# A change to a kernel

A Trainium2 kernel in raw Bass for eight cores. Each change is traced through the code before it is run; then its result is given, and at the end why.

## The inputs

From the reference program:

~~~python
kernel_name = 'mk_macaron_d1_jaxref_1024_28f417'
def setup_inputs(seed: int = 0):
    np.random.seed(seed)
    _w = jnp.asarray
    def _L0_attn_setup():
        import jax, jax.numpy as jnp
        import numpy as np
        D_MODEL = 1024
        NUM_HEADS = 16
        HEAD_DIM = D_MODEL // NUM_HEADS
        MAX_SEQ_LEN = 2048
        def _rope_tables(seq_len, head_dim):
            inv_freq = 1.0 / 10000.0 ** (jnp.arange(0, head_dim, 2, dtype=jnp.float32) / head_dim)
            pos = jnp.arange(seq_len, dtype=jnp.float32)
            freqs = jnp.einsum('i,j->ij', pos, inv_freq)
            return (jnp.cos(freqs), jnp.sin(freqs))
        def _apply_rope(x, cos_half, sin_half):
            x_even = x[..., ::2]
            x_odd = x[..., 1::2]
            rot_even = x_even * cos_half - x_odd * sin_half
            rot_odd = x_even * sin_half + x_odd * cos_half
            return jnp.stack([rot_even, rot_odd], axis=-1).reshape(x.shape)
        key = jax.random.key(seed)
        ks = jax.random.split(key, 9)
        B, S = (2, 2048)
        glorot = lambda k: jax.random.normal(k, (D_MODEL, D_MODEL), dtype=jnp.float32) * (1.0 / np.sqrt(D_MODEL))
        return {'x': jax.random.normal(ks[0], (B, S, D_MODEL), dtype=jnp.float32), 'wq': glorot(ks[1]), 'bq': jnp.zeros((D_MODEL,), jnp.float32), 'wk': glorot(ks[2]), 'bk': jnp.zeros((D_MODEL,), jnp.float32), 'wv': glorot(ks[3]), 'bv': jnp.zeros((D_MODEL,), jnp.float32), 'wo': glorot(ks[4]), 'bo': jnp.zeros((D_MODEL,), jnp.float32)}
    _L0_attn_in = _L0_attn_setup()
    def _L0_ffn_setup():
        import jax, jax.numpy as jnp
        import numpy as np
        NUM_EXPERTS = 8
        EXPERT_CAPACITY = 2.0
        DIM = 1024
        HIDDEN_DIM = 4096
        key = jax.random.key(seed)
        k_x, k_g, k_w1, k_w2 = jax.random.split(key, 4)
        n, t, d, f, e = (8, 1024, DIM, HIDDEN_DIM, NUM_EXPERTS)
        x = jax.random.normal(k_x, (n, t, d), dtype=jnp.float32)
        gate_w = jax.random.normal(k_g, (e, d), dtype=jnp.float32) * 0.02
        w1 = jax.random.normal(k_w1, (e, d, f), dtype=jnp.float32) * 0.02
        w2 = jax.random.normal(k_w2, (e, f, d), dtype=jnp.float32) * 0.02
        return {'x': x, 'gate_w': gate_w, 'w1': w1, 'w2': w2}
    _L0_ffn_in = _L0_ffn_setup()
    _d = {
        "L0_attn_x": _L0_attn_in["x"],
        "L0_attn_wq": _L0_attn_in["wq"],
        "L0_attn_bq": _L0_attn_in["bq"],
        "L0_attn_wk": _L0_attn_in["wk"],
        "L0_attn_bk": _L0_attn_in["bk"],
        "L0_attn_wv": _L0_attn_in["wv"],
        "L0_attn_bv": _L0_attn_in["bv"],
        "L0_attn_wo": _L0_attn_in["wo"],
        "L0_attn_bo": _L0_attn_in["bo"],
        "L0_ffn_gate_w": _L0_ffn_in["gate_w"],
        "L0_ffn_w1": _L0_ffn_in["w1"],
        "L0_ffn_w2": _L0_ffn_in["w2"],
    }
    _x0 = _d["L0_attn_x"]
    _d["L0_attn_x"] = jax.random.normal(jax.random.fold_in(jax.random.key(seed), 1), (8, 4096, 1024), dtype=_x0.dtype)
    del _x0
    return _d
~~~

## The kernel

This version passes the check below. Parts that the changes do not touch are left out, as marked.

~~~python
import numpy as np
from contextlib import ExitStack
from itertools import chain, count
import concourse.bass as bass
import concourse.mybir as mybir
from concourse.bass import IndirectOffsetOnAxis
from concourse.bass_utils import run_bass_kernel_spmd
F32 = mybir.dt.float32
BF16 = mybir.dt.bfloat16
U32 = mybir.dt.uint32
I32 = mybir.dt.int32
ALU = mybir.AluOpType
AF = mybir.ActivationFunctionType
AX = mybir.AxisListType.X
S_LEN, D, H, DH, E, FF = 4096, 1024, 16, 64, 8, 4096
NT = S_LEN // 128
# ... lines 17 to 19 left out
def host_consts():
# ... lines 21 to 30 left out
    for it in range(SEARCH):
# ... lines 32 to 34 left out
    tokval = np.zeros((128, NT, E, 2), np.float32)
    tokval[..., 0] = np.arange(NT)[None, :, None]
    tokval[..., 1] = np.arange(128)[:, None, None]
    c["tokval"] = tokval.reshape(128, NT * E * 2)
    c["sel4"] = np.repeat(np.eye(4, dtype=np.float32), 128, axis=1)
    c["eps"] = np.full((128, 1), 1e-5, np.float32)
# ... lines 41 to 46 left out
CONST_SPECS = {
    "ident": ([128, 128], F32, BF16), "identf": ([128, 128], F32, F32),
    "blk": ([128, 128], F32, BF16), "tri": ([128, 128], F32, BF16),
    "iota128": ([128, 128], F32, BF16), "iota8": ([128, 8], F32, BF16),
    "masks": ([128, 3 * SEARCH], U32, U32),
    "sel4": ([4, 512], F32, BF16), "eps": ([128, 1], F32, F32),
}
FFN_COUNTS = {
    "_ini": 128, "_tv": 16,
    "_ldx0": 128, "_ldx1": 128, "_ldx2": 128, "_ldx3": 128, "_xst0": 176, "_xst1": 176, "_xst2": 160,
    "_var": 32, "_sd": 32, "_xn": 32, "_trD": 32, "_trE": 32, "_gts": 32,
    "_sx": 1, "_ex": 1, "_pr": 1, "_prT": 1, "_cn": 15, "_ct": 15, "_rt": 1, "_of": 1, "_ps": 1, "_pT": 1,
    "_lA": 16, "_lM": 16, "_ls": 8, "_gat": 1024, "_xiD": 8, "_xiE": 8, "_xt": 896,
    "_hp": 256, "_gel": 256, "_yp": 128, "_yev": 128,
    "_sca0": 512, "_sca1": 512, "_sca2": 512, "_sca3": 512,
    "_w1l0": 352, "_w1l1": 352, "_w1l2": 336, "_w1l3": 336, "_w1l4": 336, "_w1l5": 336,
    "_w2A": 1024, "_w2B": 1024,
}
ATTN_SEMS = (
# ... lines 66 to 72 stand in the diff
    return 4 * (c + 1)
def first_step(gp):
    c, p = gp // 8, gp % 8
    return 16 * c * (c + 1) + p * pair_steps(c)
def stream(c):
    ca, co = c + 1, c - 1
    if c == 7:
        yield from (("apply", 22, 0), ("stats", 23, 0), ("pause", 0, 0), ("root", 23, 0), ("gate", 22, 0),
                    ("apply", 23, 0), ("pause", 0, 0), ("pause", 0, 0), ("gate", 23, 0))
    if c < 7:
        for j in range(4):
            t = {0: 4 * co - 2, 3: 4 * co}.get(j, -1)
            for part in range(6):
                if part == 0 and t >= 0:
                    yield "apply", t, 0
                yield "proj", 4 * ca + j, part
                if part == 0 and t >= 0:
                    yield "stats", t + 1, 0
                if part == 3 and t >= 0:
                    yield "root", t + 1, 0
                    yield "gate", t, 0
                if part == 5 and t >= 0:
                    yield "apply", t + 1, 0
                if j == 1 and part == 1 and co >= 1:
                    yield "gate", 4 * co - 1, 0
            if co >= 0 and j >= 2:
                t = 4 * co + 2 * (j - 2)
                yield "out", t, 0
                yield "out", t, 1
                yield "stats", t, 0
                yield "out", t + 1, 0
                yield "root", t, 0
# ... lines 105 to 125 stand in the diff
UNIT_TURN = [UNIT_BANK[:u].count(b) for u, b in enumerate(UNIT_BANK)]
def copies_on_scalar(c):
    return c <= 1
def sums_on_gpsimd(c):
    return c <= 0
PIECES = [sum(UNIT_PIECES.get(kind, 0) for kind, _i, _part in stream(c)) for c in range(8)]
AHEAD = [40, 40, 40, 40, 40, 40, 0, 0]
AHEAD_FIRST = 24
def fill_due(c, t):
    steps = 8 * pair_steps(c)
    first = sum(PIECES[:c]) + (AHEAD[c - 1] if c >= 1 else AHEAD_FIRST)
    last = sum(PIECES[:c + 1]) + AHEAD[c]
    begin = 3 * steps // 8 if c == 7 else 0
    length = steps - begin - (10 if c >= 6 else 0)
    early = 5 if c == 7 else 0
    if t < begin:
        return first + min(early, (t + 1) * early // (steps // 4))
    return first + max(early, min(last - first, early + (t + 1 - begin) * (last - first - early) // length))
# ... lines 144 to 147 left out
    for kind, i, part in stream(c):
# ... lines 149 to 154 left out
def build_program():
# ... lines 156 to 168 left out
    cdram["tokval"] = nc.dram_tensor("c_tokval", [128, NT * E * 2], F32, kind="ExternalInput").ap()
# ... lines 170 to 174 left out
    v_d = nc.dram_tensor("v_d", [8, 128, NT, 130], BF16, kind="Internal").ap()
# ... lines 176 to 178 left out
    def semaphores(stage, names):
        return {n: es.enter_context(nc.semaphore(stage + n)) for n in names}
    G = semaphores("", ("c_ld", "c_ldg", "wbf"))
    csb = {}
    for k, (sh, dt, sbdt) in CONST_SPECS.items():
        csb[k] = es.enter_context(nc.sbuf_tensor("s_" + k, sh, sbdt))
    csb["gateT"] = es.enter_context(nc.sbuf_tensor("s_gateT", [128, 64], BF16))
    def _(sync):
        for k, (sh, dt, sbdt) in CONST_SPECS.items():
            if sbdt == dt:
                sync.dma_start(out=csb[k][:], in_=cdram[k]).then_inc(G["c_ld"], 16)
    block.sync(_)
    def _(gp):
        for k, (sh, dt, sbdt) in CONST_SPECS.items():
            if sbdt != dt:
                gp.dma_start(out=csb[k][:], in_=cdram[k]).then_inc(G["c_ldg"], 16)
        gp.dma_start(out=csb["gateT"][:].rearrange("p (c e) -> p c e", c=8),
# ... lines 196 to 201 left out
    def emit_ffn(t, run, S, src, target, copy_in, fence, scored):
        ffn = ExitStack()
        sb = lambda name, sh, dt: ffn.enter_context(nc.sbuf_tensor(t + name, sh, dt))
# ... lines 205 to 225 left out
        vals4 = vals[:].rearrange("p (i e v) -> p i e v", i=NT, e=E)
        early = ExitStack()
        sbe = lambda name, sh, dt: early.enter_context(nc.sbuf_tensor(t + name, sh, dt))
# ... lines 229 to 231 left out
        bst = [sbe(f"_bst{i}", [128, 12], F32) for i in range(2)]
        mv = [sbe(f"_mv{i}", [128, 2], F32) for i in range(2)]
        sd = [sbe(f"_sd{i}", [128, 1], F32) for i in range(2)]
        rs = [sbe(f"_rs{i}", [128, 1], F32) for i in range(2)]
        mx = sbe("_mx", [128, NT], F32)
        sm = sbe("_sm", [128, NT], F32)
# ... lines 238 to 271 left out
        def _(sync):
            wait_stage(sync)
            for i in range(0 if scored else NT):
# ... lines 275 to 280 left out
            for k in range(NT if scored else NT - 4, NT):
# ... lines 282 to 295 left out
        def _(s):
            wait_stage(s)
            s.wait_ge(G["c_ld"], C_LD)
            for i in range(0 if scored else NT + 1):
                if i < NT:
                    s.wait_ge(S["_var"], at["_var"] + i + 1)
                    s.activation(out=sd[i % 2][:], in_=mv[i % 2][:, 1:2], func=AF.Sqrt, bias=csb["eps"][:]).then_inc(S["_sd"], 1)
# ... lines 303 to 309 left out
            s.activation(out=prob[:], in_=prob[:], func=AF.Exp).then_inc(S["_ex"], 1)
        block.scalar(_)
        def _(v):
# ... lines 313 to 318 left out
            for i in range(0 if scored else NT + 1):
                if i < NT:
                    v.wait_ge(S[f"_ldx{i % 4}"], at[f"_ldx{i % 4}"] + 16 * (i // 4 + 1))
                    v.bn_stats(out=bst[i % 2][:, 0:6], in_=xb[i % 4][:, 0:512])
                    v.bn_stats(out=bst[i % 2][:, 6:12], in_=xb[i % 4][:, 512:1024])
                    v.drain()
                    if i >= 2:
                        v.wait_ge(S["_sd"], at["_sd"] + i - 1)
                    v.bn_aggr(out=mv[i % 2][:], in_=bst[i % 2][:])
                    v.drain().then_inc(S["_var"], 1)
                if i >= 1:
                    k = i - 1
                    v.wait_ge(S["_sd"], at["_sd"] + k + 1)
                    v.reciprocal(out=rs[k % 2][:], in_=sd[k % 2][:])
# ... lines 333 to 336 left out
                    v.tensor_scalar(out=xnb[k % 3][:], in0=xb[k % 4][:], scalar1=mv[k % 2][:, 0:1], scalar2=rs[k % 2][:],
                                    op0=ALU.subtract, op1=ALU.mult)
                    v.drain().then_inc(S["_xn"], 1)
            if not scored:
                v.wait_ge(S["_gts"], at["_gts"] + NT)
# ... lines 342 to 345 left out
            v.tensor_tensor(out=pr3, in0=sc3, in1=mx[:].unsqueeze(2).to_broadcast([128, NT, E]), op=ALU.subtract)
# ... lines 347 to 350 left out
            v.reciprocal(out=mx[:], in_=sm[:])
            v.drain()
            v.tensor_tensor(out=pr3, in0=pr3, in1=mx[:].unsqueeze(2).to_broadcast([128, NT, E]), op=ALU.mult)
# ... lines 354 to 356 left out
            for it in range(SEARCH):
                told, tnew = thr[it % 2], thr[(it + 1) % 2]
                v.drain()
                v.tensor_tensor(out=cand[:], in0=told[:, 3:4].to_broadcast([128, 3]), in1=csb["masks"][:, 3 * it:3 * it + 3],
# ... lines 361 to 367 left out
                v.scalar_tensor_tensor(out=told[:].bitcast(F32)[:, 0:3], in0=count, scalar=CAP - 0.5, in1=cand[:].bitcast(F32),
                                       op0=ALU.is_ge, op1=ALU.mult)
# ... lines 370 to 379 left out
            v.tensor_scalar(out=low[:], in0=probT[:], scalar1=tau, scalar2=8192.0, op0=ALU.is_lt, op1=ALU.mult)
# ... lines 381 to 398 left out
            for m, r, c in ((gtm, sgt, 0), (eqm, seq, 2)):
                for hi in range(2):
                    half = slice(hi * 128, (hi + 1) * 128)
                    v.scalar_tensor_tensor(out=r[:, half], in0=r[:, half], scalar=ofc[:, c + hi:c + hi + 1], in1=m[:, half],
                                           op0=ALU.add, op1=ALU.mult)
# ... lines 404 to 409 left out
            v.tensor_copy(vals4[:, :, :, 0:2], tvs[:].rearrange("p (i e v) -> p i e v", i=NT, e=E))
            v.tensor_scalar(out=gp1[:], in0=prob[:], scalar1=0.5, scalar2=None, op0=ALU.mult)
# ... lines 412 to 437 left out
        def _(tn):
# ... lines 439 to 441 left out
            for i in range(0 if scored else NT + 1):
                if i < NT:
# ... lines 444 to 446 left out
                    for dc in range(8):
                        inst = tn.transpose(ln_tr[i % 2][:, dc * 128:(dc + 1) * 128], xnb[i % 3][:, dc * 128:(dc + 1) * 128], csb["ident"][:])
                    inst.then_inc(S["_trD"], 1)
                if i >= 1:
                    k = i - 1
                    tn.wait_ge(S["_trE"], at["_trE"] + k + 1)
                    for dc in range(8):
                        inst = tn.matmul(score[:, k * 8:(k + 1) * 8], xnT[k % 2][:, dc * 128:(dc + 1) * 128],
                                         csb["gateT"][:, dc * 8:(dc + 1) * 8], start=(dc == 0), stop=(dc == 7))
                    inst.then_inc(S["_gts"], 1)
            tn.wait_ge(S["_pr"], at["_pr"] + 1)
            for hi in range(2):
                inst = tn.transpose(tr_ps.ap()[:, hi * 128:(hi + 1) * 128], prob[:, hi * 128:(hi + 1) * 128], csb["identf"][:])
            inst.then_inc(S["_prT"], 1)
            for it in range(SEARCH):
                tn.wait_ge(S["_cn"], at["_cn"] + it + 1)
                tn.matmul(count, csb["blk"][:], cnt[:], start=True, stop=True).then_inc(S["_ct"], 1)
            tn.wait_ge(S["_rt"], at["_rt"] + 1)
            tn.matmul(offset[:, 0:4], csb["tri"][:], tot[:], start=True, stop=True)
            tn.matmul(offset[:, 4:8], csb["blk"][:], tot[:], start=True, stop=True).then_inc(S["_of"], 1)
            tn.wait_ge(S["_ps"], at["_ps"] + 1)
            for hi in range(2):
                inst = tn.transpose(tr_ps.ap()[:, hi * 128:(hi + 1) * 128], sgt[:, hi * 128:(hi + 1) * 128], csb["identf"][:])
            inst.then_inc(S["_pT"], 1)
        block.tensor(_)
        def _(gp):
# ... lines 473 to 476 left out
            def gather(e):
# ... lines 478 to 480 left out
                elif e >= 2:
# ... lines 482 to 485 left out
            def scatter(e, half, j):
                n = 16 * e + 8 * half + j
                gp.wait_ge(S["_yev"], at["_yev"] + n + 1)
                if half == 0 and j == 0:
# ... lines 490 to 492 left out
                    elif copy_in:
# ... lines 494 to 497 left out
            if not scored:
                gp.wait_ge(S["_xn"], at["_xn"] + NT)
# ... lines 500 to 504 left out
            for e in range(E):
                for m in range(10):
# ... lines 507 to 510 left out
                    elif m % 2 == 1:
# ... lines 512 to 519 left out
                for half in range(2):
                    for j in range(8):
# ... lines 522 to 524 left out
                        elif half == 0 and e >= 1 and j < 2:
# ... lines 526 to 528 left out
                        elif half == 1 and e + 1 < E:
                            load_w2(0, e + 1, j)
        block.gpsimd(_)
        def _(tn):
            def list_half(e, hf):
                tn.wait_ge(S["_lA"], at["_lA"] + 2 * e + hf + 1)
                for i16 in range(16):
                    i = 16 * hf + i16
                    inst = tn.matmul(listed, hotA[:, i16 * 128:(i16 + 1) * 128], hotB[:, i * 40:(i + 1) * 40], start=(i == 0), stop=(i == NT - 1))
                inst.then_inc(S["_lM"], 1)
            def turn(j):
                for dc in range(8):
                    inst = tn.transpose(xi_tr[j % 2][:, dc * 128:(dc + 1) * 128], xin_st[:, j * D + dc * 128:j * D + (dc + 1) * 128], csb["ident"][:])
# ... lines 542 to 592 left out
        def _(v):
            def make_list(e):
# ... lines 595 to 597 left out
                v.tensor_tensor(out=hot8[:].rearrange("p (i j) -> p i j", j=8), in0=je.to_broadcast([128, NT, 8]),
                                in1=csb["iota8"][:].unsqueeze(1).to_broadcast([128, NT, 8]), op=ALU.is_equal)
                v.drain()
                v.tensor_tensor(out=hotB[:].rearrange("p (i v j) -> p i v j", v=5, j=8),
                                in0=hot8[:].rearrange("p (i j) -> p i j", j=8).unsqueeze(2).to_broadcast([128, NT, 5, 8]),
                                in1=vals4[:, :, e, :].unsqueeze(3).to_broadcast([128, NT, 5, 8]), op=ALU.mult)
                for hf in range(2):
                    if hf == 1:
                        v.wait_ge(S["_lM"], at["_lM"] + 2 * e + 1)
                    v.tensor_tensor(out=hotA[:].rearrange("p (i q) -> p i q", q=128),
                                    in0=pe[:, 16 * hf:16 * hf + 16, :].to_broadcast([128, 16, 128]),
                                    in1=csb["iota128"][:].unsqueeze(1).to_broadcast([128, 16, 128]), op=ALU.is_equal)
# ... lines 610 to 613 left out
                v.scalar_tensor_tensor(out=idf[:], in0=lst[:, 0:8], scalar=128.0, in1=lst[:, 8:16], op0=ALU.mult, op1=ALU.add)
# ... lines 615 to 621 left out
                v.tensor_scalar(out=i2[:, :, 0], in0=idf[:], scalar1=2.0, scalar2=None, op0=ALU.mult)
                v.tensor_scalar(out=i2[:, :, 1], in0=idf[:], scalar1=2.0, scalar2=1.0, op0=ALU.mult, op1=ALU.add)
# ... lines 624 to 626 left out
            for e in range(E):
                if e + 1 < E:
                    make_list(e + 1)
                for half in range(2):
                    for j in range(8):
# ... lines 632 to 635 left out
                        v.tensor_scalar(out=ysb[n % 4][:], in0=y_ps[j % 2].ap()[:], scalar1=gts[e % 2][:, j:j + 1], scalar2=None,
                                        op0=ALU.mult).then_inc(S["_yev"], 1)
# ... lines 638 to 640 left out
    def emit_attn(t, fence, weights_free):
        att = ExitStack()
        sb = lambda name, sh, dt: att.enter_context(nc.sbuf_tensor(t + name, sh, dt))
        ps = lambda name, sh, dt: att.enter_context(nc.psum_tensor(t + name, sh, dt))
        S = semaphores(t, ATTN_SEMS)
# ... lines 646 to 648 left out
        w_sb = {m: sb("_" + m, [128, 8 * D], BF16) for m in ("wq", "wk", "wv", "wo")}
        brow = sb("_brow", [4, D], BF16)
        kbuf = [sb(f"_kb{i}", [128, S_LEN], BF16) for i in range(2)]
        vbuf = [sb(f"_vb{i}", [128, NT * 130], BF16) for i in range(2)]
# ... lines 653 to 659 left out
        cosb = [sb(f"_cos{i}", [128, 2 * 32], F32) for i in range(2)]
        sinb = [sb(f"_sin{i}", [128, 2 * 32], F32) for i in range(2)]
        nsin = sb("_nsin", [128, 32], F32)
        x2t = [sb(f"_x2t{i}", [128, D], F32) for i in range(2)]
        t1 = [sb("_t1", [128, 512], F32)[:], x2t[0][:, 0:512]]
        t2 = [sb("_t2", [128, 512], F32)[:], x2t[0][:, 512:1024]]
        qkb = [[sb(f"_rot{m}{i}", [128, D], BF16) for i in range(2)] for m in "qk"]
        P = [sb(f"_P{i}", [128, 1024], BF16) for i in range(NP)]
        oU = [sb(f"_oU{i}", [65, 512], F32) for i in range(4)]
        bc = sb("_bcr", [64, 1024], F32)
        R = [sb(f"_R{i}", [128, 8], F32) for i in range(2)]
        Rr = [sb(f"_Rr{i}", [128, 8], F32) for i in range(2)]
        xn2 = sb("_xn2", [128, D], BF16)
        xnT2 = sb("_xnT2", [128, D], BF16)
        bst = sb("_bst", [128, 12], F32)
        mv = sb("_mv", [128, 2], F32)
        nw = sb("_nw", [128, 5], F32)
        mv2 = sb("_mv2", [128, 2], F32)
# ... lines 678 to 683 stand in the diff
        o_ps = [ps(f"_o{i}", [128, 512], F32) for i in range(2)]
        ax_ps = [ps(f"_ax{i}", [128, 512], F32) for i in range(2)]
        banks = [ax_ps[0].ap(), ax_ps[1].ap()] + [s_ps[i // 2].ap()[:, i % 2 * 512:i % 2 * 512 + 512] for i in range(4)]
        def axf(u):
            return banks[UNIT_BANK[u]]
        def bank_free(u):
            return S[f"_axE{UNIT_BANK[u]}"]
        def load_kv(eng, gp):
            c, p, b = gp // 8, gp % 8, gp % 2
            if gp >= 2:
                eng.wait_ge(S["_pv"], first_step(gp - 1))
            if p == 0:
                for par in range(2):
                    eng.wait_ge(S[f"_ks{par}"], 32 * (c + 1))
                    eng.wait_ge(S[f"_vs{par}"], 32 * (c + 1))
            keys = 512 * (c + 1)
            eng.dma_start(out=kbuf[b][:, 0:keys], in_=kT_d[p][:, 0:keys]).then_inc(S[f"_kl{b}"], 16)
            eng.dma_start(out=vbuf[b][:, 0:4 * (c + 1) * 130], in_=v_d[p][:, 0:4 * (c + 1), :].rearrange("p t v -> p (t v)")).then_inc(S[f"_vl{b}"], 16)
        def _(sync):
# ... lines 703 to 707 left out
            def load_x(i):
                if i < NT:
# ... lines 710 to 712 left out
            def load_angles(k):
                if k < 16:
                    if k >= 2:
                        sync.wait_ge(S["_rp"], 8 * (k - 1))
# ... lines 717 to 723 left out
            def turn_x(i):
                if i < NT:
# ... lines 726 to 729 left out
            def turn_q(i):
                ca, j = i // 4, i % 4
                sync.wait_ge(S["_rp"], 4 * i + 2)
# ... lines 733 to 736 left out
            def turn_k(i):
                sync.wait_ge(S["_rp"], 4 * i + 4)
# ... lines 739 to 745 left out
            def load_x1(i):
                if i < 2:
                    sync.wait_ge(S["_rp"], 32)
                elif i in (28, 29, 30):
                    sync.wait_ge(S["_xn"], NT)
                else:
                    before = i - 2 if i < 28 else 26
                    sync.wait_ge(S["_n2"], before + 1)
                    sync.wait_ge(S[f"_xs{before % 2}"], 16 * (before // 2 + 1))
                sync.dma_start(out=x2s[i][:], in_=x_res[i * 128:(i + 1) * 128, :]).then_inc(S[x1_loaded[i][0]], 16)
            def store_x2(i):
                sync.wait_ge(S["_x2v"], 2 * (i + 1))
                sync.dma_start(out=out[i * 128:(i + 1) * 128, :], in_=x2s[i][:]).then_inc(S[f"_xs{i % 2}"], 16)
            def turn_x2(i):
                sync.wait_ge(S["_n2"], i + 1)
                if i < 28:
                    sync.wait_ge(S["_gs"], i)
                elif i < 30:
# ... lines 764 to 770 stand in the diff
                    for i in (28, 29, 30):
                        load_x1(i)
                for kind, i, part in stream(c):
                    if kind == "proj":
                        if part == 0:
                            load_x(i + 3)
                            turn_x(i + 1)
                            if i % 4 >= 1:
                                store_v(i - 1)
                                store_k(i - 1)
                            if i % 2 == 1:
                                load_angles(i // 2 + 1)
                            if i in (8, 9):
                                load_x1(i - 8)
                        for p in range(9):
                            if (part, p) == (2, 4):
                                turn_q(i)
                            if (part, p) == (4, 6):
                                turn_k(i)
                            yield
                    elif kind == "out":
                        for p in range(9):
                            if i % 4 == 2 and (part, p) == (0, 5) and c < 7:
                                store_v(4 * c + 7)
                                store_k(4 * c + 7)
# ... lines 796 to 802 stand in the diff
                        elif i == 26:
                            load_x1(31)
                    elif kind in ("gate", "pause"):
                        yield
                if c < 1:
                    store_v(4 * c + 7)
                    store_k(4 * c + 7)
            def sums_out(gp):
                b = gp % 2
                for h in range(2):
                    sync.wait_ge(S["_oE"], 2 * gp + h + 1)
                    sync.dma_start(out=R[b][:, 4 * h:4 * h + 4], in_=oU[2 * b + h][64:65, :]).then_inc(S[f"_rS{b}"], 16)
            def shares_out(gp):
                sync.wait_ge(S["_rc"], gp + 1)
                sync.dma_start(out=rl_d[gp % 2].rearrange("h (p j) -> p h j", j=4),
                               in_=Rr[gp % 2][:].rearrange("p (h j) -> p h j", h=2)).then_inc(S[f"_rd{gp % 2}"], 16)
            def shares_back(gp):
                sync.wait_ge(S[f"_rd{gp % 2}"], 16 * (gp // 2 + 1))
# ... lines 821 to 832 left out
                    gp = 8 * c + p
                    for k in range(pair_steps(c)):
                        if k == 0 and gp >= 2:
                            shares_back(gp - 2)
                        if k == 1 and p < 7 and c == 7:
                            load_kv(sync, gp + 1)
                        if k == 2 and gp >= 1:
                            sums_out(gp - 1)
                        due = fill_due(c, p * pair_steps(c) + k) + 1
                        for done in range(done + 1, due + 1):
                            next(pieces, None)
                        if p == 7 and c < 7 and k == max(2, keys_ready(c) - 7 * pair_steps(c)):
                            load_kv(sync, gp + 1)
                        if k == pair_steps(c) - 1 and gp >= 1:
                            shares_out(gp - 1)
            for _x in pieces:
                pass
            shares_back(62)
# ... lines 851 to 856 stand in the diff
        def _(gp_):
            wait_stage(gp_)
            for r, m in enumerate(("bq", "bk", "bv", "bo")):
                gp_.dma_start(out=brow[r:r + 1, :], in_=bqkvo[m]).then_inc(S["_bl"], 16)
            zero = gp_.to_reg(0.0)
            def fill(c):
                for kind, i, part in stream(c):
                    for _p in range(8):
                        yield
                    m, half = part // 2, part % 2
                    if m < 2:
                        r = 4 * i + part
                        gp_.wait_ge(S["_rt"], r + 1)
                        if i >= 2 and half == 0:
                            gp_.wait_ge(S[f"_{'qk'[m]}t{i % 2}"], 16 * (i // 2))
                        gp_.tensor_tensor(out=qkb[m][i % 2][:, half * 512:(half + 1) * 512], in0=t1[r % 2], in1=t2[r % 2],
                                          op=ALU.add).then_inc(S["_rp"], 1)
                    yield
# ... lines 875 to 894 left out
        def _(s):
            wait_stage(s)
            units = count()
            def fill(c):
                for kind, i, part in stream(c):
# ... lines 900 to 911 left out
                    elif kind == "gate":
                        next(units)
                        yield
            s.wait_ge(S["_vone"], 1)
            for _x in fill(-1):
                pass
            pieces, done = chain.from_iterable(fill(c) for c in range(8) if copies_on_scalar(c)), 0
            for c in range(8):
                for p in range(8):
                    gp = 8 * c + p
                    for k in range(pair_steps(c)):
                        g = first_step(gp) + k
                        q0 = 128 * k if k < 4 else 0
                        s.wait_ge(S["_qk"], g + 1)
                        if g >= NP:
                            s.wait_ge(S["_pv"], g - NP + 1)
                        s.activation(out=P[g % NP][:].rearrange("p (h q) -> p h q", h=2)[:, :, q0:512],
                                     in_=s_ps[g % 2].ap().rearrange("p (h q) -> p h q", h=2)[:, :, q0:512],
                                     func=AF.Exp, scale=0.125).then_inc(S["_ex"], 1)
                        if k == 2 and p < 7 and c < 7:
                            load_kv(s, gp + 1)
# ... lines 933 to 938 stand in the diff
            units = count()
            def project(i, m, half):
                u = next(units)
                if UNIT_TURN[u] > 0:
                    tn.wait_ge(bank_free(u), UNIT_TURN[u])
                if i == 0 and half == 0:
                    tn.wait_ge(S["_" + m], 16)
                    tn.wait_ge(S["_bl"], 64)
                for dc in range(8):
                    tn.matmul(axf(u), xnT[i % 2][:, dc * 128:(dc + 1) * 128],
                              w_sb[m][:, dc * D + half * 512:dc * D + half * 512 + 512], start=(dc == 0), stop=False)
                    yield
                r = ("wq", "wk", "wv").index(m)
                tn.matmul(axf(u), csb["sel4"][:, r * 128:(r + 1) * 128], brow[:, half * 512:(half + 1) * 512],
                          start=False, stop=True).then_inc(S["_axD"], 1)
                yield
            def out_project(co, j, half):
                u = next(units)
                tn.wait_ge(bank_free(u), UNIT_TURN[u])
                if co == 0:
                    tn.wait_ge(S["_wo"], 16)
                for p in range(8):
                    tn.wait_ge(S["_nm"], 8 * co + p + 1)
                    tn.matmul(axf(u), OT[co % 2][:, p * 512 + j * 128:p * 512 + (j + 1) * 128],
                              w_sb["wo"][:, p * D + half * 512:p * D + half * 512 + 512], start=(p == 0), stop=False)
                    yield
                tn.matmul(axf(u), csb["sel4"][:, 3 * 128:4 * 128], brow[:, half * 512:(half + 1) * 512],
                          start=False, stop=True).then_inc(S["_axD"], 1)
                yield
# ... lines 968 to 974 stand in the diff
                inst.then_inc(S["_axD"], 1)
                yield
            def fill(c):
                for kind, i, part in stream(c):
                    if kind == "proj":
                        if part == 0:
                            tn.wait_ge(S[f"_xt{i % 2}"], 16 * (i // 2 + 1))
                        yield from project(i, ("wq", "wk", "wv")[part // 2], part % 2)
                    elif kind == "out":
                        yield from out_project(i // 4, i % 4, part)
                    elif kind == "gate":
                        yield from gate(i)
                    elif kind == "pause":
                        yield
            def score(gp, k):
                c, p = gp // 8, gp % 8
                g = first_step(gp) + k
# ... lines 992 to 1030 left out
            for c in range(8):
                for p in range(8):
                    gp = 8 * c + p
                    for k in range(pair_steps(c)):
# ... lines 1035 to 1037 left out
                        elif k == 3:
                            weigh(gp, 0)
                        elif k < 2 and gp >= 1:
# ... lines 1041 to 1053 left out
        def _(v):
            wait_stage(v)
            units = count()
            def ln_stats(i):
                if i < NT:
                    v.wait_ge(S[f"_xl{i % 3}"], 16 * (i // 3 + 1))
                    v.bn_stats(out=bst[:, 0:6], in_=xb[i % 3][:, 0:512])
                    v.bn_stats(out=bst[:, 6:12], in_=xb[i % 3][:, 512:1024])
                    v.drain()
                    v.bn_aggr(out=mv[:], in_=bst[:])
                    v.drain()
            def root(mean_var, work):
                ve, half_ve, y, z, w = (work[:, k:k + 1] for k in range(5))
                v.tensor_scalar(out=ve, in0=mean_var[:, 1:2], scalar1=1e-5, scalar2=None, op0=ALU.add)
                v.drain()
                v.tensor_scalar(out=z.bitcast(I32), in0=ve.bitcast(I32), scalar1=1, scalar2=None, op0=ALU.logical_shift_right)
                v.tensor_scalar(out=half_ve, in0=ve, scalar1=-0.5, scalar2=None, op0=ALU.mult)
                v.drain()
                v.tensor_scalar(out=y.bitcast(I32), in0=z.bitcast(I32), scalar1=-1.0, scalar2=float(0x5f3759df), op0=ALU.mult, op1=ALU.add)
                for _r in range(3):
                    v.drain()
                    v.tensor_scalar(out=w, in0=y, scalar1=y, scalar2=half_ve, op0=ALU.mult, op1=ALU.mult)
                    v.drain()
                    v.tensor_scalar(out=y, in0=w, scalar1=1.5, scalar2=y, op0=ALU.add, op1=ALU.mult)
                v.drain()
            def ln_root(i):
                if i < NT:
                    root(mv, nw)
            def ln_apply(i):
                if i < NT:
                    if i >= 2:
                        v.wait_ge(S[f"_xt{i % 2}"], 16 * (i // 2))
                    v.tensor_scalar(out=xnb[i % 2][:], in0=xb[i % 3][:], scalar1=mv[:, 0:1], scalar2=nw[:, 2:3],
                                    op0=ALU.subtract, op1=ALU.mult).then_inc(S["_xn"], 1)
            def rotate(c, u, i, m, half):
                k, j = i // 2, i % 2
                if half == 0 and m == 0:
# ... lines 1091 to 1093 left out
                    v.tensor_scalar(out=nsin[:], in0=sinb[k % 2][:, j * 32:(j + 1) * 32], scalar1=-1.0, scalar2=None, op0=ALU.mult)
# ... lines 1095 to 1101 left out
                if sums_on_gpsimd(c) and r >= 2:
                    v.wait_ge(S["_rp"], r - 1)
                elif not sums_on_gpsimd(c) and r == 32:
                    v.wait_ge(S["_rp"], 32)
                v.wait_ge(S["_axD"], u + 1)
                v.tensor_tensor(out=t1[n].rearrange("p (h f) -> p h f", f=32), in0=axf(u).rearrange("p (h f) -> p h f", f=32),
                                in1=cos.to_broadcast([128, 16, 32]), op=ALU.mult)
                v.tensor_tensor(out=b[:, :, 0, :], in0=a[:, :, 1, :], in1=nsin[:].unsqueeze(1).to_broadcast([128, 8, 32]), op=ALU.mult)
                v.tensor_tensor(out=b[:, :, 1, :], in0=a[:, :, 0, :], in1=sin.to_broadcast([128, 8, 32]), op=ALU.mult).then_inc(bank_free(u), 1)
                v.drain().then_inc(S["_rt"], 1)
                if not sums_on_gpsimd(c):
                    if half == 0:
                        v.wait_ge(S[f"_{'qk'[m]}t{i % 2}"], 16 * (i // 2))
                    v.tensor_tensor(out=qkb[m][i % 2][:, half * 512:(half + 1) * 512], in0=t1[n], in1=t2[n],
                                    op=ALU.add).then_inc(S["_rp"], 1)
            def add_residual(i, half):
                u = next(units)
                v.wait_ge(S["_axD"], u + 1)
                if half == 0:
                    v.wait_ge(S[x1_loaded[i][0]], x1_loaded[i][1])
                x2 = x2s[i][:, half * 512:(half + 1) * 512]
# ... lines 1123 to 1141 stand in the diff
                v.tensor_copy(scores[:, i * 8:(i + 1) * 8], axf(u)[:, 0:8]).then_inc(bank_free(u), 1)
                v.drain().then_inc(S["_gs"], 1)
            def fill(c):
                for kind, i, part in stream(c):
                    if kind == "proj":
                        for _p in range(8):
                            yield
                        u = next(units)
                        if part < 4:
                            rotate(c, u, i, part // 2, part % 2)
                        elif not copies_on_scalar(c):
                            v.wait_ge(S["_axD"], u + 1)
                            v.wait_ge(S[f"_vs{i % 2}"], 16 * (i // 2))
                            v.tensor_copy(vst[i % 2][:].rearrange("p (h f) -> p h f", f=65)[:, 8 * (part - 4):8 * (part - 4) + 8, 0:64],
                                          axf(u).rearrange("p (h f) -> p h f", f=64)).then_inc(bank_free(u), 1)
                            v.drain().then_inc(S["_vr"], 1)
                        if part == 1:
                            ln_stats(i + 2)
                        elif part == 2:
                            ln_root(i + 2)
                        elif part == 4:
                            ln_apply(i + 2)
                        yield
                    elif kind == "out":
                        for _p in range(8):
                            yield
                        add_residual(i, part)
                        yield
                    elif kind == "stats":
                        ln2_stats(i)
                    elif kind == "root":
# ... lines 1173 to 1178 stand in the diff
                    elif kind == "pause":
                        yield
            def take(gp):
                v.wait_ge(S["_pv"], first_step(gp) + pair_steps(gp // 8))
                for h in range(2):
                    v.tensor_copy(oU[2 * (gp % 2) + h][:], o_ps[h].ap()[0:65, :]).then_inc(S["_oE"], 1)
            def invert(gp):
                v.wait_ge(S[f"_rS{gp % 2}"], 32 * (gp // 2 + 1))
                v.reciprocal(out=Rr[gp % 2][:], in_=R[gp % 2][:]).then_inc(S["_rc"], 1)
            def share(gp):
                c, p = gp // 8, gp % 8
                v.wait_ge(S["_bc"], 16 * (gp + 1))
                v.drain()
                for h in range(2):
                    inst = v.tensor_tensor(out=OT[c % 2][64 * h:64 * h + 64, p * 512:(p + 1) * 512], in0=oU[2 * (gp % 2) + h][0:64, :],
                                           in1=bc[:, h * 512:(h + 1) * 512], op=ALU.mult)
                inst.then_inc(S["_nm"], 1)
            for i in range(2):
# ... lines 1197 to 1205 left out
            pieces, done = chain.from_iterable(fill(c) for c in range(8)), 0
            for c in range(8):
                for p in range(8):
                    gp = 8 * c + p
                    for k in range(pair_steps(c)):
                        if k == 1 and gp >= 1:
                            take(gp - 1)
                        due = fill_due(c, p * pair_steps(c) + k)
                        for done in range(done + 1, due + 1):
                            next(pieces, None)
                        if k == pair_steps(c) - 1:
                            if gp >= 2:
                                share(gp - 2)
                                v.drain()
                            if gp >= 1:
                                invert(gp - 1)
            for _x in pieces:
# ... lines 1223 to 1230 stand in the diff
        block.vector(_)
        att.close()
        return [(S["_xs0"], 256), (S["_xs1"], 256), (S["_ns0"], 256), (S["_ns1"], 256), (S["_gs"], NT)]
    ffn_sems = semaphores("f", FFN_COUNTS)
    done1 = emit_ffn("a", 0, ffn_sems, x_in, x_res, True, [], False)
    done2 = emit_attn("c", done1, (ffn_sems["_yp"], 16 * E - 8))
    done3 = emit_ffn("b", 1, ffn_sems, out, out, False, done2, True)
    def _(sync):
        for sem, value in done3:
            sync.wait_ge(sem, value)
    block.sync(_)
    es.close()
    return nc
def make_in_maps(L0_attn_x, L0_attn_wq, L0_attn_bq, L0_attn_wk, L0_attn_bk,
                 L0_attn_wv, L0_attn_bv, L0_attn_wo, L0_attn_bo,
                 L0_ffn_gate_w, L0_ffn_w1, L0_ffn_w2):
    consts = host_consts()
# ... lines 1248 to 1275 left out
~~~

## The check

Each version is built for the chip and then run in the instruction-level simulator with its race detector on. The run must end, and the outputs must be finite and agree with the reference within bounds. A version can fail by a data race, a semaphore race, a deadlock, NaN or inf, wrong values, a read of memory that it has not written, or a refusal by the build. The simulator fills memory that was never written with NaN and refuses most reads of bytes that still belong to an earlier tile. The race detector takes semaphore waits and drains, with what follows from them, as order. Queue order serves between TensorE's matmuls and transposes, except in the row-tile case below; on another engine it does not order a compute instruction's write after an earlier compute instruction's read, whatever the distance. It also counts as data races, when nothing orders them, two engines on one PSUM bank and 32-partition quadrant, reads included; two matmuls from different row tiles of one tiling mode into one bank and quadrant; and two Pool instructions in which different Q7 cores both read or both write the same 16 partitions, the cores being counted from each operand's start partition. A wait on an engine's compute instruction covers its earlier compute instructions. Most reads of SBUF or PSUM bytes last written under another tensor's name are refused, padding included.

## Change 1, to the kernel above

~~~diff
--- before.py
+++ after.py
@@ -66,7 +66,7 @@
     "_wq", "_wk", "_wv", "_wo", "_bl", "_xl0", "_xl1", "_xl2", "_cs0", "_cs1", "_xn", "_axD",
     "_axE0", "_axE1", "_axE2", "_axE3", "_axE4", "_axE5", "_rt", "_vone", "_rp", "_vr", "_xt0", "_xt1", "_qt0", "_qt1", "_kt0", "_kt1", "_ks0", "_ks1", "_vs0", "_vs1", "_kl0", "_kl1", "_vl0", "_vl1",
     "_qk", "_ex", "_pv", "_mk", "_oE", "_rS0", "_rS1", "_rc", "_rd0", "_rd1", "_bc", "_nm",
-    "_xr0", "_xr1", "_x2v", "_xs0", "_xs1", "_n2", "_ns0", "_ns1", "_nt0", "_nt1", "_gs",
+    "_xr0", "_xr1", "_x2v", "_xs0", "_xs1", "_n2", "_ns0", "_ns1", "_nt0", "_nt1", "_gs", "_st", "_sd", "_rb",
 )
 NP = 4
 def pair_steps(c):
@@ -105,21 +105,28 @@
                 if j == 3:
                     yield "gate", t - 1, 0
                 yield "out", t + 1, 1
-    else:
-        for t in range(4 * co, 4 * co + 4):
+    elif c == 7:
+        for t in range(24, 28):
             yield "out", t, 0
-            if t > 4 * co:
-                yield "root", t - 1, 0
-                yield "apply", t - 1, 0
-            elif c == 8:
+            if t > 24:
                 yield "root", t - 1, 0
                 yield "apply", t - 1, 0
             yield "out", t, 1
             yield "stats", t, 0
-            if t > 4 * co or c == 8:
+            if t > 24:
                 yield "gate", t - 1, 0
-    if c == 8:
-        yield from (("root", 31, 0), ("apply", 31, 0), ("gate", 31, 0))
+    else:
+        for t in range(28, 32):
+            yield "out", t, 0
+            if t > 28:
+                yield "norm", t - 1, 0
+            yield "out", t, 1
+            yield "stats", t, 0
+            if t == 28:
+                yield "gate", 27, 0
+        yield "norm", 31, 0
+        for t in range(28, 32):
+            yield "gate", t, 0
 UNIT_PIECES = {"proj": 9, "out": 9, "gate": 1, "pause": 1}
 UNITS = [event for c in range(-1, 9) for event in stream(c) if event[0] in ("proj", "out", "gate")]
 UNIT_BANK = [u % 6 if u < 24 else u % 2 for u in range(len(UNITS))]
@@ -678,6 +685,8 @@
         nw2 = sb("_nw2", [128, 5], F32)
         x2s = [x2t[i % 2] for i in range(28)] + [xb[0], xb[1], xb[2], x2t[0]]
         x1_loaded = [(f"_xr{i % 2}", 16 * (i // 2 + 1)) for i in range(28)] + [("_xl0", 192), ("_xl1", 192), ("_xl2", 176), ("_xr0", 240)]
+        late = t1[0]
+        x2_turned = [(f"_nt{i % 2}", 16 * (i // 2 + 1)) for i in range(30)] + [("_xt0", 272), ("_xt1", 272)]
         xn2s = [xn2] * 28 + [xnb[0], xnb[1], qkb[0][0], qkb[0][1]]
         xnT2s = [xnT2] * 28 + [xnT[0], xnT[1], kst[0], kst[1]]
         s_ps = [ps(f"_s{i}", [128, 1024], F32) for i in range(2)]
@@ -764,7 +773,7 @@
                     sync.wait_ge(S["_axD"], units_through(NT - 1))
                 else:
                     sync.wait_ge(S[f"_ks{i % 2}"], 256)
-                sync.dma_start_transpose(out=xnT2s[i][:].rearrange("p (c s) -> p c s", c=8), in_=xn2s[i][:]).then_inc(S[f"_nt{i % 2}"], 16)
+                sync.dma_start_transpose(out=xnT2s[i][:].rearrange("p (c s) -> p c s", c=8), in_=xn2s[i][:]).then_inc(S[x2_turned[i][0]], 16)
                 sync.dma_start(out=xn_sp[i * 128:(i + 1) * 128, :], in_=xn2s[i][:]).then_inc(S[f"_ns{i % 2}"], 16)
             def fill(c):
                 if c == 7:
@@ -796,7 +805,7 @@
                             yield
                         if part == 1:
                             store_x2(i)
-                    elif kind == "apply":
+                    elif kind in ("apply", "norm"):
                         turn_x2(i)
                         if i + 2 < 28:
                             load_x1(i + 2)
@@ -851,6 +860,7 @@
             sums_out(63)
             shares_out(63)
             shares_back(63)
+            turn_x2(27)
             for _x in fill(8):
                 pass
         block.sync(_)
@@ -933,6 +943,19 @@
                         due = fill_due(c, p * pair_steps(c) + k)
                         for done in range(done + 1, due + 1):
                             next(pieces, None)
+            s.wait_ge(S["_rp"], 4 * NT)
+            s.activation(out=late[:, 20:21], in_=csb["eps"][:], func=AF.Sqrt)
+            for k in range(5):
+                if k < 4:
+                    s.wait_ge(S["_st"], k + 1)
+                    s.activation(out=late[:, 8 + k:9 + k], in_=late[:, 2 * k + 1:2 * k + 2], func=AF.Sqrt, bias=csb["eps"][:]).then_inc(S["_sd"], 1)
+                if k >= 1:
+                    i = 27 + k
+                    s.wait_ge(S["_rb"], k)
+                    s.wait_ge(S[f"_{'xq'[i // 30]}t{i % 2}"], 256)
+                    s.activation(out=xn2s[i][:], in_=x2s[i][:], func=AF.Identity, scale=late[:, 11 + k:12 + k],
+                                 bias=late[:, 15 + k:16 + k]).then_inc(S["_n2"], 1)
+            s.activation(out=late[:, 21:22], in_=csb["eps"][:], func=AF.Exp)
         block.scalar(_)
         def _(tn):
             wait_stage(tn)
@@ -968,7 +991,7 @@
             def gate(i):
                 u = next(units)
                 tn.wait_ge(bank_free(u), UNIT_TURN[u])
-                tn.wait_ge(S[f"_nt{i % 2}"], 16 * (i // 2 + 1))
+                tn.wait_ge(S[x2_turned[i][0]], x2_turned[i][1])
                 for dc in range(8):
                     inst = tn.matmul(axf(u)[:, 0:8], xnT2s[i][:, dc * 128:(dc + 1) * 128], csb["gateT"][:, dc * 8:(dc + 1) * 8],
                                      start=(dc == 0), stop=(dc == 7))
@@ -1123,19 +1146,29 @@
                 v.tensor_tensor(out=x2, in0=x2, in1=axf(u), op=ALU.add).then_inc(bank_free(u), 1)
                 v.drain().then_inc(S["_x2v"], 1)
             def ln2_stats(i):
+                into = mv2[:] if i < 28 else late[:, 2 * (i - 28):2 * (i - 28) + 2]
                 v.bn_stats(out=bst[:, 0:6], in_=x2s[i][:, 0:512])
                 v.bn_stats(out=bst[:, 6:12], in_=x2s[i][:, 512:1024])
                 v.drain()
-                v.bn_aggr(out=mv2[:], in_=bst[:])
-                v.drain()
+                v.bn_aggr(out=into, in_=bst[:])
+                if i < 28:
+                    v.drain()
+                else:
+                    v.drain().then_inc(S["_st"], 1)
             def ln2_apply(i):
-                if 1 <= i < 28:
+                if i >= 1:
                     v.wait_ge(S[f"_nt{(i - 1) % 2}"], 16 * ((i - 1) // 2 + 1))
                     v.wait_ge(S[f"_ns{(i - 1) % 2}"], 16 * ((i - 1) // 2 + 1))
-                elif i >= 28:
-                    v.wait_ge(S[f"_{'xq'[i // 30]}t{i % 2}"], 256)
                 v.tensor_scalar(out=xn2s[i][:], in0=x2s[i][:], scalar1=mv2[:, 0:1], scalar2=nw2[:, 2:3],
                                 op0=ALU.subtract, op1=ALU.mult).then_inc(S["_n2"], 1)
+            def ln2_scale(i):
+                k = i - 28
+                v.wait_ge(S["_sd"], k + 1)
+                v.reciprocal(out=late[:, 12 + k:13 + k], in_=late[:, 8 + k:9 + k])
+                v.drain()
+                v.tensor_scalar(out=late[:, 16 + k:17 + k], in0=late[:, 2 * k:2 * k + 1], scalar1=-1.0, scalar2=late[:, 12 + k:13 + k],
+                                op0=ALU.mult, op1=ALU.mult)
+                v.drain().then_inc(S["_rb"], 1)
             def take_scores(i):
                 u = next(units)
                 v.wait_ge(S["_axD"], u + 1)
@@ -1173,6 +1206,8 @@
                         root(mv2, nw2)
                     elif kind == "apply":
                         ln2_apply(i)
+                    elif kind == "norm":
+                        ln2_scale(i)
                     elif kind == "gate":
                         take_scores(i)
                         yield
@@ -1223,8 +1258,9 @@
                 pass
             take(63)
             share(62)
-            v.drain()
+            root(mv2, nw2)
             invert(63)
+            ln2_apply(27)
             share(63)
             for _x in fill(8):
                 pass
~~~

### Trace

1. The hunks in order.
- `ATTN_SEMS` gains `_st`, `_sd`, `_rb`.
- `stream(7)` is respelled. `stream(8)` drops root/apply 27, gains `norm` 28..31, and moves gates 28..31 to its end.
- `late = t1[0]` is used as scratch columns. `x2_turned` sends tiles 30 and 31 to `_xt0`/`_xt1` at 272.
- Sync: `turn_x2` uses `x2_turned`, `norm` behaves like `apply`, and `turn_x2(27)` follows `shares_back(63)`.
- ScalarE: a tail of Sqrt, Identity and Exp activations.
- `gate` waits through `x2_turned`.
- VectorE: `ln2_stats` writes into `late`, `ln2_apply` is limited to tiles up to 27, `ln2_scale` is new, and the drain after `share(62)` becomes `root`, with `ln2_apply(27)` after `invert(63)`.

2. Names and counts. With prefix "c" the new semaphores are `c_st`, `c_sd`, `c_rb`. The FFN set has prefix "f", and `c_ld`/`c_ldg` differ. The attention list has about 62 names, the FFN about 60 and G three, so the 256 on the core, of which some are reserved, suffice.

3. Does `stream(7)` alter the fill schedule? For t=24..27 the events are out, root/apply t-1, out, stats, gate t-1, as before with co=6. `PIECES[7]` is unchanged. `norm` counts no unit, and every engine takes its units from the same stream. Gate 27 still follows out 28 part 1; gates 28..31 are the last four units. PSUM reuse keeps `tn.wait_ge(bank_free(u), UNIT_TURN[u])`, computed from the new list.

4. Is `late` free? `t1[0]` is the tensor `_t1`, not `x2t[0]`. ScalarE first waits `_rp >= 4*NT` = 128. Rotations add four per tile over 32 tiles, on the add that reads t1, so all reads are over. VectorE's own `bn_aggr` into `late` follows `v.drain()`. GpSimd's reads end with c=0, and `r == 32` waits for `_rp` 32. Columns: 0..7 mean/var, 8..11 sd, 12..15 reciprocal, 16..19 bias, 20 and 21 dummies. None overlap, and each is written before it is read.

5. Tile 27. Stats 27 ends `stream(7)` with a drain; later stats go to `late`, so `mv2` keeps tile 27. After `share(62)`, `root(mv2, nw2)` has several drains and ends with one, so the `_rc` from `invert(63)` still follows the reads of `bc`, which the removed drain ensured. `ln2_apply(27)` waits `_nt0` and `_ns0` >= 16*14 = 224, which `turn_x2(26)` supplies. Sync empties its stream-7 pieces before the final `shares_back(62)`, so that transpose is issued. `turn_x2(27)` waits `_n2` 28 and `_gs` 27. Gate 26 belongs to `stream(7)`. `share(63)` needs `shares_back(63)`, which precedes `turn_x2(27)`. No cycle.

6. The ScalarE loop by hand. k=0: `_st` 1 comes after out 28, then sd0 and `_sd` 1. VectorE takes gate 27, adds out 29 part 0, then norm 28 waits `_sd` 1 and raises `_rb` 1. k=1: `_st` 2 comes after out 29 part 1; VectorE reaches it because norm 28 needs only `_sd` 1. Then i=28 waits `_rb` 1 and `_xt0` 256. k=3: `_st` 4, sd3, then i=30 with `_rb` 3 and `_qt0` 256. k=4: i=31 with `_rb` 4 and `_qt1` 256. VectorE never waits `_n2` there, and sync has loaded x1 28..31 during `stream(7)`, 31 at apply 26. Is there a deadlock through sync, which blocks in `turn_x2(28)` until stats 29? TensorE's out 29 depends on banks and `_nm`, not on sync, so it runs on.

7. Do new writes hit unfinished readers? `xn2s[28]` and `[29]` are `xnb`, read by `turn_x`, covered by `_xt` 256; `xn2s[30]` and `[31]` are `qkb[0]`, covered by `_qt` 256, with writers covered by `_rp` 128. `x2s[i]` is ordered by `add_residual`'s drain and then `_rb`. Destinations `xnT` and `kst` keep the `_axD` and `_ks` waits.

8. Can a wait be met by another tile's increments? The Trainium skill's page on DMA warns that two DMAs in flight on one semaphore can fill each other's count. Gate 27 waits `_nt1` 224, and `turn_x2(29)` adds to the same one. It needs `_n2` 30, so `_rb` 2, which VectorE issues after `take_scores(27)`, itself after the gate's wait. Ordered. Gate 28 waits `_nt0` 240, which 28 completes; 30 now goes to `_xt0`. `turn_x2(30)` follows `_n2` 31, after ScalarE's wait for `_xt0` 256 and TensorE's projection of tile 30. Gates wait 272. `_n2` passes from VectorE to ScalarE in order: the 28th increment precedes `_rb` 1.

9. Operands. Identity takes [128,1] fp32 `scale` and `bias`, which the skill's ScalarE page allows as per-partition pointers. `ln2_scale` mixes an immediate and a pointer, like `root`. The value is x*rs - mean*rs with rs = 1/sqrt(var+1e-5), the same normalisation. Drains separate reciprocal, bias product and `_rb`.

10. The last activation, `late[:, 21:22]` with Exp, carries no increment and comes after the last `_n2`. The returned fence (`_xs`, `_ns`, `_gs`) does not cover it. After `att.close()` the next stage may place another tensor on those four bytes. ScalarE's own `_ex` in that stage covers it for whoever waits there, which includes VectorE's work after the softmax and what follows from that. Exposed are only writes before `_ex`, among them the row maxima, `prob`, the tokval load and early weight loads. Addresses depend on allocation lines left out. `_t1` lies after 64 KiB of projection weights plus k and v buffers, so a hit on those few tensors is possible but not shown.

11. Weighing: waits, turns and values all close. The riskiest shared accesses are tiles 28..31 of `_nt`/`_xt`, closed by `("_xt0", 272)` and gate 27's place in the stream. The unfenced Exp write is the one open point, a possible data race into the next stage. The forecast is a pass, with that reservation.

Verdict before the run: it passes the check (chance of passing: 70 in 100).

### Result

The version passed the check. It also gave the right result on a Trainium2 chip.

## Why change 1 passed

A near version failed with a semaphore race:

~~~text
SemaphoreRace: SP (I-14214) increments semaphore 207:c_nt0 from 240 to 256 and is not ordered after PE (I-29123)'s wait for it >= 240, which can be met by SP (I-14202) (incremented it to 240) and also by this update: on hardware the wait may pass after either.
~~~

From that version to this one:

~~~diff
--- before.py
+++ after.py
@@ -687,4 +687,5 @@
         x1_loaded = [(f"_xr{i % 2}", 16 * (i // 2 + 1)) for i in range(28)] + [("_xl0", 192), ("_xl1", 192), ("_xl2", 176), ("_xr0", 240)]
         late = t1[0]
+        x2_turned = [(f"_nt{i % 2}", 16 * (i // 2 + 1)) for i in range(30)] + [("_xt0", 272), ("_xt1", 272)]
         xn2s = [xn2] * 28 + [xnb[0], xnb[1], qkb[0][0], qkb[0][1]]
         xnT2s = [xnT2] * 28 + [xnT[0], xnT[1], kst[0], kst[1]]
@@ -773,5 +774,5 @@
                 else:
                     sync.wait_ge(S[f"_ks{i % 2}"], 256)
-                sync.dma_start_transpose(out=xnT2s[i][:].rearrange("p (c s) -> p c s", c=8), in_=xn2s[i][:]).then_inc(S[f"_nt{i % 2}"], 16)
+                sync.dma_start_transpose(out=xnT2s[i][:].rearrange("p (c s) -> p c s", c=8), in_=xn2s[i][:]).then_inc(S[x2_turned[i][0]], 16)
                 sync.dma_start(out=xn_sp[i * 128:(i + 1) * 128, :], in_=xn2s[i][:]).then_inc(S[f"_ns{i % 2}"], 16)
             def fill(c):
@@ -991,5 +992,5 @@
                 u = next(units)
                 tn.wait_ge(bank_free(u), UNIT_TURN[u])
-                tn.wait_ge(S[f"_nt{i % 2}"], 16 * (i // 2 + 1))
+                tn.wait_ge(S[x2_turned[i][0]], x2_turned[i][1])
                 for dc in range(8):
                     inst = tn.matmul(axf(u)[:, 0:8], xnT2s[i][:, dc * 128:(dc + 1) * 128], csb["gateT"][:, dc * 8:(dc + 1) * 8],
~~~

The easiest place to break is the count that says a late tile's transpose has landed. `stream(8)` now puts all four gates, 28 to 31, after `"norm", 31`. Before the change, gate 28's `take_scores` stood ahead of `ln2_apply(30)` on VectorE, so tile 30's transpose came after gate 28's wait. Now `turn_x2(30)` itself waits only for `_n2` 31 and `_ks0` 256, and the `_n2` increment needs `_rb` 3, not the gate.

The near version kept `_nt{i % 2}` for every tile. Its message shows the result: PE waits for `c_nt0` >= 240 (gate 28, 16*15), SP raises it from 240 to 256 (tile 30), and nothing orders the two. The message names the missing order after the wait; order after the increments that the wait counted would also have served, and tile 30's increment has neither. The Trainium skill's DMA page gives the physical reason, that increments of two DMAs in flight can together fill one count.

Here `x2_turned` sends tiles 30 and 31 to `_xt0` and `_xt1` at 272, used by both the transpose and `gate`. Reuse of those is ordered: the projections' waits for 256 precede `_rp` 128, on which ScalarE waits, and ScalarE also waits for `_xt0` and `_xt1` 256 before the later `_n2`. Tiles 28 and 29 stay on `_nt`: they need `_rb` 1 and 2, which VectorE raises after `take_scores(27)`.

The trace in hindsight. Step 8 decided it, on the cause that the near version's message confirms.

Step 2 is false in "the FFN about 60": `FFN_COUNTS` holds 48 names; with 62 attention names and three in G the printed total is 113. Step 5 is false in "Stats 27 ends `stream(7)`": gate 26 is the last event.

Step 10 rested on left-out allocation lines. The uncovered Exp write is as described, and the passing version has it. The check shows no race from it at these addresses, and the chip run gave the right result; other placements were not run.

To carry over. When gates that wait on a parity-shared DMA semaphore are moved behind later tiles' transposes, check for each wait whether the next increment of that semaphore is still ordered after it, or after the increments that it counts. If late tiles are given another semaphore, check that semaphore's earlier waits too.
